# A change to a kernel

A Trainium2 kernel in raw Bass. Each change is traced through the code before it is run; then its result is given, and at the end why.

## The inputs

From the reference program:

~~~python
kernel_name = 'mk_seq_preln_d2_jaxref_r4_9aa738'
~~~

The reference program's inputs, by name, type and shape:

~~~text
L0_attn_x: float32 [4, 512, 512]
L0_attn_W_qkv: float32 [1536, 512]
L0_attn_W_o: float32 [512, 512]
L0_ffn_w1: float32 [1365, 512]
L0_ffn_w3: float32 [1365, 512]
L0_ffn_w2: float32 [512, 1365]
L1_attn_W_xproj: float32 [160, 512]
L1_attn_W_dt: float32 [512, 128]
L1_attn_b_dt: float32 [512]
L1_attn_A_log: float32 [512, 16]
L1_attn_D_param: float32 [512]
L1_ffn_ln1_w: float32 [512]
L1_ffn_ln2_w: float32 [512]
L1_ffn_kv_d_w: float32 [512, 128]
L1_ffn_q_d_w: float32 [512, 128]
L1_ffn_k_u_w: float32 [128, 256]
L1_ffn_v_u_w: float32 [128, 512]
L1_ffn_q_u_w: float32 [128, 256]
L1_ffn_rope_k_w: float32 [512, 256]
L1_ffn_rope_q_w: float32 [128, 256]
L1_ffn_o_w: float32 [512, 512]
L1_ffn_sh_gate: float32 [512, 256]
L1_ffn_sh_up: float32 [512, 256]
L1_ffn_sh_down: float32 [256, 512]
L1_ffn_r_gate: float32 [7, 512, 256]
L1_ffn_r_up: float32 [7, 512, 256]
L1_ffn_r_down: float32 [7, 256, 512]
L1_ffn_router_w: float32 [512, 7]
L1_ffn_router_b: float32 [7]
~~~

## The kernel

This version passes the check below. Parts that the changes do not touch are left out, as marked.

~~~python
from contextlib import ExitStack
import numpy as np
import concourse.bass as bass
from concourse import mybir
F32 = mybir.dt.float32
F32R = mybir.dt.float32r
BF16 = mybir.dt.bfloat16
U32 = mybir.dt.uint32
ALU = mybir.AluOpType
ACT = mybir.ActivationFunctionType
AX = mybir.AxisListType
P = 128
B, T, C = 4, 512, 512
NT = T // P
NK = C // P
# ... lines 16 to 19 left out
HID = int(2 * C * 4 / 3)
NM = -(-HID // P)
NS = 16
RANK = 128
NR = 7
NE = NR + 1
EI = 256
ESIZE = 2 * NK * EI + 2 * C
TSIZE = 2 * NK * P + C
QKV = 3 * C
SCALE = HD ** -0.5
# ... lines 31 to 77 left out
def build(nc, x_in, pack_in, packb_in, wqkv_in, tern_in, exp_in, tern_q, out):
    KB = 1024
# ... lines 80 to 98 left out
    ring = at("ring", [P, 3, ESIZE], F32, "ring")
    tern = at("tern", [P, 3, TSIZE], F32R, "tern")
    X = at("X", [P, NT, C], F32, "keep")
    ACC = at("ACC", [P, NT, C], F32, "keep", 8 * KB)
    XET = at("XET", [P, NK, T], F32, "keep", 16 * KB)
    XN = at("XN", [P, 2, C], F32, "keep", 24 * KB)
# ... lines 105 to 112 left out
    MV = small("MV", [P, NT, 2])
    RS = small("RS", [P, NT, 4])
# ... lines 115 to 118 left out
    NMX = small("NMX", [P, 4])
# ... lines 120 to 126 left out
    RT = small("RT", [P, NT, 8])
    RT2 = small("RT2", [P, NT, 8])
# ... lines 129 to 131 left out
    XNT = at("XNT", [P, NK, T], F32, "arena", 16 * KB)
# ... lines 133 to 136 left out
    AO = (at("AOA", [P, NT, C], F32, "arena", 58 * KB), at("AOD", [P, NT, C], F32, "tern"))
# ... lines 138 to 141 left out
    KVD = at("KVD", [P, T], F32, "tern", 8 * KB)
    QD = at("QD", [P, T], F32, "tern", 10 * KB)
    PD = at("PD", [P, 3, T], F32, "arena", 48 * KB)
    PTD = at("PTD", [P, 3, T], F32, "arena", 54 * KB)
# ... lines 146 to 152 left out
    DL = at("DL", [P, NK, T], F32, "arena")
    U = at("U", [P, NK, T], F32, "arena", 8 * KB)
# ... lines 155 to 157 left out
    DR = at("DR", [P, T], F32, "arena", 48 * KB)
# ... lines 159 to 161 left out
    GE = at("GE", [P, 2, 2, T], F32, "arena", 50 * KB)
    ETH = at("ETH", [P, 2, T], F32, "arena", 58 * KB)
    EG1 = at("EG1", [P, 2, T], F32, "arena", 62 * KB)
# ... lines 165 to 168 left out
    def cst(name):
        a, b = PACK[name]
        return pack[:, a:b]
    wo = cst("wo").rearrange("p (k n) -> p k n", k=NK)
    wo1 = cst("wo1").rearrange("p (k n) -> p k n", k=NK)
    wx = cst("wx").rearrange("p (k n) -> p k n", k=NK)
    wbc = cst("wbc").rearrange("p (k n) -> p k n", k=NK)
    wdt = cst("wdt")
# ... lines 177 to 180 left out
    wr = cst("wr").rearrange("p (k n) -> p k n", k=NK)
# ... lines 182 to 190 left out
    wqkv = ring[:, 0:2, :].rearrange("p s n -> p (s n)").rearrange("p (k n) -> p k n", k=NK)
# ... lines 192 to 195 left out
    with ExitStack() as ctx:
        ps = ctx.enter_context(nc.psum_tensor("ps", [P, 8, 512], F32))
        sems = []
        def sem(name):
            s = ctx.enter_context(nc.semaphore(name))
            sems.append(s.num)
            return s
        x_loaded = sem("x_loaded")
        const_loaded = sem("const_loaded")
# ... lines 205 to 210 stand in the diff
        abs_sums = sem("abs_sums")
        abs_total = sem("abs_total")
# ... lines 213 to 216 left out
        x_added = sem("x_added")
# ... lines 218 to 222 left out
        y_base = sem("y_base")
# ... lines 224 to 227 left out
        lat_copied = sem("lat_copied")
        qk_done = sem("qk_done")
        v_done = sem("v_done")
# ... lines 231 to 255 left out
        b_g = sem("b_g")
        b_hi = sem("b_hi")
        b_lo = sem("b_lo")
        b_down = sem("b_down")
        b_out = sem("b_out")
        c_dr = sem("c_dr")
        c_drs = sem("c_drs")
        c_bc = sem("c_bc")
        c_split = sem("c_split")
        c_z = sem("c_z")
        c_abs = sem("c_abs")
# ... lines 267 to 280 left out
        e_logit = sem("e_logit")
        e_zb = sem("e_zb")
        e_sig = sem("e_sig")
        e_step = sem("e_step")
        e_gate = sem("e_gate")
        e_up = sem("e_up")
        e_tanh = sem("e_tanh")
        e_g1 = sem("e_g1")
        e_ge = sem("e_ge")
        e_down = sem("e_down")
        e_acc = sem("e_acc")
# ... lines 292 to 298 left out
        def tile(i):
            return slice(i * P, (i + 1) * P)
# ... lines 301 to 304 left out
        def t_emptied(eng, key):
            eng.wait_ge(t_free[T_ENGINE[key]], T_COUNT[key])
        def pe_norm(pe, k, i):
            pe.wait_ge(n_xn, 4 * k + i + 1)
            bank = t_bank(pe, ("norm", k, i))
            for j in range(NK):
                last = pe.transpose(ps[:, bank, tile(j)], XN[:, i % 2, tile(j)], ident)
            last.then_inc(t_full, 1)
        def pe_stack(pe, s, g, i):
            pe.wait_ge(stack_ready, 2 * (NG * NT * s + NT * g + i + 1))
            bank = t_bank(pe, ("stack", s, g, i))
            for j in range(2 * GH):
                last = pe.transpose(ps[:, bank, tile(j)],
# ... lines 318 to 320 left out
        def pe_project(pe, s, w):
            for i in range(NT):
                pe.wait_ge(a_head if s == 0 else d_head, NH)
                bank = t_bank(pe, ("heads", s, i))
                for j in range(NK):
                    last = pe.transpose(ps[:, bank, tile(j)], AO[s][:, i, tile(j)], ident)
                last.then_inc(t_full, 1)
# ... lines 328 to 330 left out
        def pe_project_tile(pe, s, w, i):
            t_emptied(pe, ("heads", s, i))
# ... lines 333 to 343 stand in the diff
                    pe.wait_ge(v_copied, i - 1)
                for part in range(3):
                    bank = 2 + 3 * (i % 2) + part
                    for k in range(NK):
                        last = pe.matmul(ps[:, bank], XNT[:, k, tile(i)], wqkv[:, k, part * C:(part + 1) * C],
                                         start=(k == 0), stop=(k == NK - 1))
                    if part:
                        last.then_inc(qk_done if part == 1 else v_done, 1)
            for i in range(NT):
                pe_stack(pe, 0, 0, i)
            for h in range(NH):
# ... lines 355 to 360 left out
                for n, (unit, col, width) in enumerate(A_UNIT):
# ... lines 362 to 364 left out
                    for kt in (k for k in range(NT) if A_PLACE[k][0] == unit):
# ... lines 366 to 369 left out
                        last = pe.matmul(ps[:, 2 + u % 4, off:off + P], identb, mask_t, start=False, stop=True,
# ... lines 371 to 379 left out
        def pe_A_pv(pe, h):
# ... lines 381 to 383 left out
            for i in range(NT):
                for kt in range(i + 1):
                    col = A_PLACE[kt][1] + (i - kt) * P
# ... lines 387 to 397 stand in the diff
                if m == 0:
                    t_emptied(pe, ("norm", 1, NT - 1))
                for n in range(2):
                    if m >= 2:
                        pe.wait_ge(b_g if n else b_g1, m - 1)
                    for k in range(NK):
                        for a in range(2):
                            w = (n * NK + k) * P
                            last = pe.matmul(ps[:, h_bank(m) + n], tern[:, m % 3, w:w + P], parts[a][:, k],
                                             start=(k + a == 0), stop=(k == NK - 1 and a == 1))
                    last.then_inc(b_h3 if n else b_h1, 1)
# ... lines 409 to 414 stand in the diff
                                         tern[:, m % 3, 2 * NK * P:TSIZE],
                                         start=(m + a == 0), stop=(m == NM - 1 and a == 1),
                                         skip_group_check=True)
                last.then_inc(b_down, 1)
            up(0)
            for m in range(1, NM):
# ... lines 421 to 439 stand in the diff
                pe.wait_ge(c_relu, NK)
                pe.wait_ge(c_abs, NK)
            if n >= 2:
                pe.wait_ge(c_bu, 2 * (n - 1))
# ... lines 444 to 465 stand in the diff
                    pe.wait_ge(p_copied, i - 1)
                    pe.wait_ge(v_copied, NT + i - 1)
                b0 = 2 + 3 * (i % 2)
                pe.matmul(ps[:, b0], QD[:, tile(i)], wq, start=True, stop=True)
                pe.matmul(ps[:, b0 + 1, 0:C // 2], KVD[:, tile(i)], wk, start=True, stop=True)
                for k in range(NK):
                    last = pe.matmul(ps[:, b0 + 1, C // 2:C], XNT[:, k, tile(i)], wkr[:, k],
                                     start=(k == 0), stop=(k == NK - 1))
                last.then_inc(qk_done, 1)
                pe.matmul(ps[:, b0 + 2], KVD[:, tile(i)], wv, start=True, stop=True).then_inc(v_done, 1)
# ... lines 476 to 480 left out
            for u in range(NU + 4):
# ... lines 482 to 496 left out
                if 2 <= u < NU + 2:
# ... lines 498 to 500 left out
                    for kt in range(v % NT + 1):
                        last = pe.transpose(ps[:, bank, tile(kt)], PD[:, v % 3, tile(kt)], ident)
                    last.then_inc(t_full, 1)
                if u >= 4:
# ... lines 505 to 509 left out
                    for kt in range(i + 1):
                        last = pe.matmul(ps[:, 6 + h % 2, 33 * i:33 * i + 33], PTD[:, v % 3, tile(kt)],
                                         V1[:, kt, h], start=(kt == 0), stop=(kt == i))
                    last.then_inc(d_pv, 1)
# ... lines 514 to 525 stand in the diff
            if v >= 3:
# ... lines 527 to 543 stand in the diff
            if d >= 2:
# ... lines 545 to 574 stand in the diff
            v.bn_aggr(MV[:, i], ST6[:, i]).then_inc(n_aggr, 1)
        def v_normalize(v, k, i):
            v.wait_ge(n_rstd, 4 * k + i + 1)
            v.wait_ge(n_aggr, 4 * k + i + 1)
            n = T_INDEX["norm", k, i]
            if i >= 2:
                v.wait_ge(t_full, n - 1)
            elif k:
                v.wait_ge(t_full, T_INDEX["norm", k - 1, i + 2] + 1)
            if k == 4:
                v.tensor_scalar(XN[:, i % 2], ACC[:, i], RS[:, i, 1:2], None, ALU.mult).then_inc(n_xn, 1)
                v.wait_ge(n_xn, 4 * k + i + 1)
                v.tensor_tensor(ACC[:, i], ACC[:, i], X[:, i], ALU.add).then_inc(y_base, 1)
# ... lines 588 to 596 stand in the diff
                            ps[:, T_BANK["norm", k, i]].rearrange("p (j t) -> p j t", j=NK),
                            w.rearrange("p (j t) -> p j t", t=1).to_broadcast([P, NK, P]),
                            ALU.mult).then_inc(t_free["dve"], 1)
        def evac_stack(eng, copy, s, g, i):
# ... lines 601 to 612 left out
        def v_head(v, s, h):
# ... lines 614 to 619 left out
            v.wait_ge(recip_done, NH * s + h + 1)
# ... lines 621 to 633 stand in the diff
                    qk = ps[:, b0:b0 + 2, :].rearrange("p b (h d) -> p (b h) d", d=HD)
# ... lines 635 to 637 left out
                    v.tensor_tensor(M1[:], qk, cos_a[:, i:i + 1, :].to_broadcast([P, 32, HD]),
                                    ALU.mult).then_inc(rope_parts, 1)
                    for z in range(2):
                        v.tensor_tensor(M2[:, :, z::2], qk[:, :, 1 - z::2],
                                        sin_a[:, i:i + 1, z::2].to_broadcast([P, 32, HD // 2]),
                                        ALU.mult).then_inc(rope_parts, 1)
                    v.tensor_reduce(SS[:, i], SQ[:], AX.X, ALU.add).then_inc(ss_ready, 1)
# ... lines 645 to 662 left out
            for i in range(NT + 1):
                if i < NT:
                    v.wait_ge(proj_done, i + 1)
                    v.tensor_tensor(X[:, i], X[:, i], ps[:, 2 + i], ALU.add).then_inc(x_added, 1)
                    v.wait_ge(x_added, i + 1)
# ... lines 668 to 680 stand in the diff
                    if m >= 2:
                        v.wait_ge(b_g, m - 1)
                    v.scalar_tensor_tensor(BG1[:, m % 2], BTH[:, m % 2], 1.0, ps[:, h_bank(m)], ALU.add,
                                           ALU.mult).then_inc(b_g1, 1)
                if m:
                    j = m - 1
                    v.wait_ge(b_hi, j + 1)
                    if j >= 2:
                        v.wait_ge(b_down, j - 1)
                    v.tensor_tensor(BGL[:, j % 2], BG[:, j % 2], BGH[:, j % 2].bitcast(F32),
                                    ALU.subtract).then_inc(b_lo, 1)
                if m < NM:
# ... lines 693 to 697 left out
                    v.tensor_tensor(BG[:, m % 2], BG1[:, m % 2], ps[:, h_bank(m) + 1], ALU.mult).then_inc(b_g, 1)
            v.wait_ge(b_down, NM)
            for i in range(NT + 1):
                if i < NT:
                    v.scalar_tensor_tensor(X[:, i], ps[:, 4 + i], THR[:, 7:8], X[:, i], ALU.mult,
                                           ALU.add).then_inc(x_added, 1)
                    v.wait_ge(x_added, NT + i + 1)
# ... lines 705 to 713 stand in the diff
            v.wait_ge(c_split, 2)
            for p0 in (32, 64):
                v.tensor_copy(BCS[p0:p0 + 32], R1[p0:p0 + 32]).then_inc(c_split, 1)
            v.wait_ge(c_split, 4)
# ... lines 718 to 727 stand in the diff
            v.wait_ge(c_delta, 1)
            v.tensor_tensor(U[:], DL[:], XNT[:], ALU.mult).then_inc(c_u, 1)
        def row(n, c):
            return ps[:, 6 * (1 - n % 2) + c:6 * (1 - n % 2) + c + 1, :].to_broadcast([P, 2, T])
        def v_C_in(v, u):
            n, q = divmod(u, 2)
# ... lines 734 to 752 left out
        def v_C_steps(v):
            v_C_in(v, 0)
            for u in range(2 * NS):
                if u + 1 < 2 * NS:
                    if u:
                        v_C_out(v, u - 1)
                    v_C_in(v, u + 1)
                    v_C_scan(v, u)
                else:
                    v_C_out(v, u - 1)
                    v_C_scan(v, u)
                    v_C_out(v, u)
                yield
        def v_E_gate(v, q):
# ... lines 767 to 829 stand in the diff
                r = ps[:, b0:b0 + 2, C // 2:C].rearrange("p s (h d) -> p s h d", d=RD)
# ... lines 831 to 850 left out
            for u in range(NU + 4):
                h, i = divmod(u, NT)
                if u < NU:
# ... lines 854 to 856 left out
                    v.tensor_reduce(NMX[:, u % 4:u % 4 + 1], ps[:, 2 + u % 3, 0:(i + 1) * P], AX.X, ALU.max,
# ... lines 858 to 861 left out
                    copy_p(v, v.tensor_copy, u - 2)
# ... lines 863 to 868 stand in the diff
                    v.wait_ge(y_base, i + 1)
                    v.tensor_tensor(ACC[:, i], ACC[:, i], ps[:, 2 + i], ALU.add).then_inc(x_added, 1)
                    v.wait_ge(x_added, 2 * NT + i + 1)
                    v_stats(v, 4, i, ACC[:, i])
                if i:
                    v_normalize(v, 4, i - 1)
                    v_evac_scaled(v, 4, i - 1, XET, cst("ln2"))
        def v_route(v):
            step = [0]
            def link(ins):
                step[0] += 1
# ... lines 880 to 886 stand in the diff
            link(v.tensor_scalar(PR[:, :, 0:NR], RT2[:, :, 0:NR], 0.5, 0.5, ALU.mult, ALU.add))
            for i in range(NT):
                ins = v.max(V8[:, i], PR[:, i])
            link(ins)
            for i in range(NT):
                ins = v.max_index(I8[:, i], V8[:, i], PR[:, i])
            link(ins)
            link(v.tensor_copy(IF8[:], I8[:]))
            link(v.tensor_tensor(RSUM[:], V8[:, :, 0], V8[:, :, 1], ALU.add))
            link(v.tensor_scalar(RSUM[:], RSUM[:], 2 * SCALING, None, ALU.mult))
            link(v.reciprocal(RSUM[:], RSUM[:]))
            iota = cst("iota").rearrange("p (o e) -> p o e", o=1).to_broadcast([P, NT, 8])
            for n, r in enumerate((RT, RT2)):
                link(v.tensor_tensor(r[:], iota, IF8[:, :, n:n + 1].to_broadcast([P, NT, 8]), ALU.is_equal))
                link(v.tensor_tensor(r[:], r[:], V8[:, :, n:n + 1].to_broadcast([P, NT, 8]), ALU.mult))
            link(v.tensor_tensor(RT[:], RT[:], RT2[:], ALU.add))
            link(v.tensor_tensor(W8[:, :, 0:NR], RT[:, :, 0:NR],
                                 RSUM[:].rearrange("p (i o) -> p i o", o=1).to_broadcast([P, NT, NR]),
                                 ALU.mult))
# ... lines 906 to 912 stand in the diff
                b0 = 2 + 3 * (i % 2)
                s.wait_ge(qk_done, i + 1)
                if i:
                    s.wait_ge(ss_ready, i)
                s.activation(SQ[:], ps[:, b0:b0 + 2, :].rearrange("p b (h d) -> p (b h) d", d=HD),
                             ACT.Square).then_inc(qk_squared, 1)
                s_v(s, 0, i)
                if i:
                    s_stack(s, 0, i - 1)
            s_stack(s, 0, NT - 1)
            for i in range(2):
                s_stack(s, 1, i)
            for u in range(3 * NH):
                h = u // 3
                _, col, width = A_UNIT[u % 3]
                s.wait_ge(a_scores, u + 1)
                if h >= 2:
                    s.wait_ge(a_pv, h - 1)
                s.activation(PT[:, h % 2, col:col + width], ps[:, 2 + u % 4, 0:width], ACT.Exp,
                             scale=SCALE).then_inc(a_exp, 1)
                if u % 3 == 2:
                    for j in range(2):
                        if stack_of(h + 1, j):
                            s_stack(s, *stack_of(h + 1, j))
            for i in range(NT):
                s_copy_bank(s, ("heads", 0, i), AOT[:, :, tile(i)])
        def s_stack(s, g, i):
# ... lines 940 to 943 left out
            for z in range(2):
                st, qn = stack_parts(g, i, z)
                s.copy(st[:, :, HIGH[z]], qn).then_inc(stack_hi, 1)
# ... lines 947 to 957 stand in the diff
                    s.wait_ge(b_g1, m - 1)
                s.activation(BTH[:, m % 2], ps[:, h_bank(m)], ACT.Tanh, scale=THR[:, 6:7]).then_inc(b_tanh, 1)
                s.wait_ge(b_g, m + 1)
# ... lines 961 to 974 stand in the diff
            s.activation(U[:], U[:], ACT.Ln, bias=1.0).then_inc(c_ln, 1)
        def s_C_decay(s, u):
            n, q = divmod(u, 2)
            if u == 0:
                s.wait_ge(c_delta, 1)
                s.wait_ge(c_zero, 1)
            if u >= 2:
                s.wait_ge(c_scan, u - 1)
            for jj in range(2):
# ... lines 984 to 1006 stand in the diff
                qn = QN[:, i].rearrange("p (s h) d -> p s h d", s=2)
                for z, scale in enumerate((SCALE, 1.0)):
                    ins = s.activation(qn[:, z, :, 0:RD],
                                       ps[:, b0 + z, 0:C // 2].rearrange("p (h d) -> p h d", d=RD),
                                       ACT.Copy, scale=scale)
# ... lines 1012 to 1016 left out
            for u in range(NU + 2):
                h, i = divmod(u, NT)
                if u < NU:
# ... lines 1020 to 1022 left out
                    s.activation(PD[:, u % 3, 0:(i + 1) * P], ps[:, 2 + u % 3, 0:(i + 1) * P], ACT.Exp,
                                 bias=NMX[:, u % 4:u % 4 + 1]).then_inc(d_exp, 1)
                    if i % 2 and stack_of(h, i // 2) and T_ENGINE[("stack", 1, *stack_of(h, i // 2))] == "act":
                        evac_stack(s, s.copy, 1, *stack_of(h, i // 2))
                if u >= 2 and T_ENGINE["p", u - 2] == "act":
# ... lines 1028 to 1035 stand in the diff
                count[0] += 1
                ins.then_inc(pool_step, 1)
# ... lines 1038 to 1115 left out
        def prologue():
            with nc.Block() as block:
# ... lines 1118 to 1146 left out
                def _(v):
# ... lines 1148 to 1163 left out
                    for m in range(NM + 1):
# ... lines 1165 to 1170 left out
                        if m:
# ... lines 1172 to 1175 left out
                            for n, c in enumerate(cols):
                                v.scalar_tensor_tensor(TQ[:, j % 2, c], WT[:, j, c], THR[:, n:n + 1],
                                                       TG[:, j % 2, c], ALU.is_gt,
                                                       ALU.subtract).then_inc(quant_ready, 1)
# ... lines 1180 to 1233 stand in the diff
                    link = pool_steps(p)
                    p_A(p, link)
                    for i in range(NT):
                        p_rstd(p, link, 2, i)
                    p.wait_ge(b_down, NM)
# ... lines 1239 to 1241 left out
            clear()
        def finish():
# ... lines 1244 to 1265 stand in the diff
            step(x_rows[bass.ds(b, 1)].rearrange("o p i c -> (o p) i c"),
                 out_rows[bass.ds(b - 1, 1)].rearrange("o p i c -> (o p) i c"), True)
# ... lines 1268 to 1317 left out
    tern = np.zeros((NM, P, TSIZE), np.float32)
# ... lines 1319 to 1325 left out
    experts = np.zeros((NE, P, ESIZE), np.float32)
# ... lines 1327 to 1329 left out
        experts[e] = np.concatenate([channel_blocks(g), channel_blocks(u), channel_blocks(d)], 1)
# ... lines 1331 to 1337 left out
    tern_q = nc.dram_tensor("tern_q", (NM, P, TSIZE), F32, kind="Internal").ap()
# ... lines 1339 to 1342 left out
~~~

## The check

Each version is built for the chip and then run in the instruction-level simulator with its race detector on. The run must end, and the outputs must be finite and agree with the reference within bounds. A version can fail by a data race, a semaphore race, a deadlock, NaN or inf, wrong values, a read of memory that it has not written, or a refusal by the build. The simulator fills memory that was never written with NaN and refuses most reads of bytes that still belong to an earlier tile. The race detector takes semaphore waits and drains, with what follows from them, as order. Queue order serves between TensorE's matmuls and transposes, except in the row-tile case below; on another engine it does not order a compute instruction's write after an earlier compute instruction's read, whatever the distance. It also counts as data races, when nothing orders them, two engines on one PSUM bank and 32-partition quadrant, reads included; two matmuls from different row tiles of one tiling mode into one bank and quadrant; and two Pool instructions in which different Q7 cores both read or both write the same 16 partitions, the cores being counted from each operand's start partition. A wait on an engine's compute instruction covers its earlier compute instructions. Most reads of SBUF or PSUM bytes last written under another tensor's name are refused, padding included.

## Change 1, to the kernel above

~~~diff
--- before.py
+++ after.py
@@ -205,6 +205,7 @@
         wqkv_loaded = sem("wqkv_loaded")
         tern_loaded = [sem(f"tern_loaded{j}") for j in range(3)]
         exp_loaded = [sem(f"exp_loaded{j}") for j in range(3)]
+        next_loaded = sem("next_loaded")
         stored = sem("stored")
         quant_stored = [sem("quant_stored0"), sem("quant_stored1")]
         init_done = sem("init_done")
@@ -333,11 +334,20 @@
             for k in range(NK):
                 last = pe.matmul(ps[:, 2 + i], AOT[:, k, tile(i)], w[:, k], start=(k == 0), stop=(k == NK - 1))
             last.then_inc(proj_done, 1)
-        def pe_A(pe):
+        def pe_A(pe, experts):
+            if experts:
+                pe_logits(pe)
+                pe_E_up(pe, 0, 0)
+                pe_E_up(pe, 0, 1)
             for i in range(NT):
                 pe_norm(pe, 0, i)
+            if experts:
+                for i in range(NT):
+                    pe_E_down(pe, 0, i)
             for i in range(NT):
                 t_emptied(pe, ("norm", 0, i))
+                if i == 1 and experts:
+                    pe.wait_ge(e_acc, NT)
                 if i >= 2:
                     pe.wait_ge(rope_parts, 3 * (i - 1))
                     pe.wait_ge(qk_squared, i - 1)
@@ -387,11 +397,21 @@
                     last = pe.matmul(ps[:, 6 + h % 2, 33 * i:33 * i + 33], PT[:, h % 2, col:col + P],
                                      V1[:, kt, h], start=(kt == 0), stop=(kt == i))
             last.then_inc(a_pv, 1)
+        def e_slot(e):
+            return (e + 2) % 3
         def h_bank(m):
             return 2 * (1 - m % 2)
-        def pe_B(pe):
-            for i in range(NT):
+        def pe_B(pe, experts):
+            for i in range(2):
                 pe_norm(pe, 1, i)
+            if experts:
+                pe_E_up(pe, 1, 0)
+            for i in range(2, NT):
+                pe_norm(pe, 1, i)
+            if experts:
+                pe_E_up(pe, 1, 1)
+                for i in range(NT):
+                    pe_E_down(pe, 1, i)
             parts = (XNH, XNL)
             def up(m):
                 pe.wait_ge(tern_loaded[m % 3], 16 * (m // 3 + 1))
@@ -409,6 +429,8 @@
             def down(m):
                 pe.wait_ge(b_hi, m + 1)
                 pe.wait_ge(b_lo, m + 1)
+                if m == 0 and experts:
+                    pe.wait_ge(e_acc, 2 * NT)
                 for i in range(NT):
                     for a in range(2):
                         last = pe.matmul(ps[:, 4 + i], (BGH, BGL)[a][:, m % 2, tile(i)],
@@ -421,19 +443,36 @@
                 up(m)
                 down(m - 1)
             down(NM - 1)
-        def pe_C_prep(pe):
-            for i in range(NT):
+        def z_bank(j):
+            return (0, 1, 6, 7)[j]
+        def pe_C_prep(pe, experts):
+            if experts:
+                pe.wait_ge(b_g, NM)
+                pe_E_up(pe, 2, 0)
+            for i in range(2):
                 pe_norm(pe, 2, i)
+            if experts:
+                pe_E_gate_up(pe, 2, 1, 0)
+            for i in range(2, NT):
+                pe_norm(pe, 2, i)
+            if experts:
+                pe_E_gate_up(pe, 2, 1, 1)
             t_emptied(pe, ("norm", 2, NT - 1))
+            pe.wait_ge(x_added, 2 * NT)
             for k in range(NK):
-                last = pe.matmul(ps[:, 2], wx[:, k], XNT[:, k], start=(k == 0), stop=(k == NK - 1))
+                last = pe.matmul(ps[:, 6], wx[:, k], XNT[:, k], start=(k == 0), stop=(k == NK - 1))
             last.then_inc(c_dr, 1)
             for k in range(NK):
-                last = pe.matmul(ps[0:96, 3], wbc[:, k], XNT[:, k], start=(k == 0), stop=(k == NK - 1))
+                last = pe.matmul(ps[0:96, 7], wbc[:, k], XNT[:, k], start=(k == 0), stop=(k == NK - 1))
             last.then_inc(c_bc, 1)
             pe.wait_ge(c_drs, 1)
             for j in range(NK):
-                pe.matmul(ps[:, 4 + j], wdt[:, tile(j)], DR[:], start=True, stop=True).then_inc(c_z, 1)
+                if j == NK - 1:
+                    pe.wait_ge(c_split, 2)
+                pe.matmul(ps[:, z_bank(j)], wdt[:, tile(j)], DR[:], start=True, stop=True).then_inc(c_z, 1)
+            if experts:
+                for i in range(NT):
+                    pe_E_down(pe, 2, i)
         def pe_C_rows(pe, n):
             if n == 0:
                 pe.wait_ge(c_split, 6)
@@ -444,22 +483,34 @@
                 pe.wait_ge(c_hc, 2 * (n - 1))
             pe.matmul(ps[:, 6 * (1 - n % 2)], sel[:, n], BCS[:], start=True, stop=True).then_inc(c_rowB, 1)
             pe.matmul(ps[:, 6 * (1 - n % 2) + 1], sel[:, NS + n], BCS[:], start=True, stop=True).then_inc(c_rowC, 1)
-        def pe_C_out(pe):
+        def pe_C_out(pe, experts):
+            e = NE - 1
+            if experts:
+                for i in range(NT):
+                    pe_E_down(pe, e - 1, i)
+                pe_E_up(pe, e, 0)
             pe.wait_ge(c_yt, NK)
             for i in range(NT):
                 bank = t_bank(pe, ("y", i))
                 for j in range(NK):
                     last = pe.transpose(ps[:, bank, tile(j)], Y[:, j, tile(i)], ident)
                 last.then_inc(t_full, 1)
-        def pe_D(pe):
+                if experts and i % 2:
+                    pe_E_gate_up(pe, e, 1, i // 2)
             for i in range(NT):
                 pe_norm(pe, 3, i)
+                if experts and i % 2:
+                    pe_E_down(pe, e, i - 1)
+                    pe_E_down(pe, e, i)
+        def pe_D(pe, experts):
             t_emptied(pe, ("norm", 3, NT - 1))
             for n, w in enumerate((wkvd, wqd)):
                 for k in range(NK):
-                    last = pe.matmul(ps[:, 2 + n], w[:, k], XNT[:, k], start=(k == 0), stop=(k == NK - 1))
+                    last = pe.matmul(ps[:, 6 + n], w[:, k], XNT[:, k], start=(k == 0), stop=(k == NK - 1))
                 last.then_inc(lat_done, 1)
             pe.wait_ge(lat_copied, 2)
+            if experts:
+                pe.wait_ge(e_acc, NT * NE)
             for i in range(NT):
                 if i >= 2:
                     pe.wait_ge(rope_parts, 3 * NT + 3 * (i - 1))
@@ -514,12 +565,6 @@
             pe_project(pe, 1, wo1)
             for i in range(NT):
                 pe_norm(pe, 4, i)
-            for i in range(NT):
-                t_emptied(pe, ("norm", 4, i))
-                for k in range(NK):
-                    last = pe.matmul(ps[:, 7, 8 * i:8 * i + 8], XET[:, k, tile(i)], wr[:, k],
-                                     start=(k == 0), stop=(k == NK - 1))
-            last.then_inc(e_logit, 1)
         def copy_p(eng, copy, v):
             key = ("p", v)
             eng.wait_ge(t_full, T_INDEX[key] + 1)
@@ -527,17 +572,28 @@
                 eng.wait_ge(d_pv, v - 2)
             n = (v % NT + 1) * P
             copy(PTD[:, v % 3, 0:n], ps[:, T_BANK[key], 0:n]).then_inc(t_free[T_ENGINE[key]], 1)
+        def e_banks(e):
+            return (6, 7, 6, 7) if e < 2 else (2, 3, 4, 5)
+        def pe_logits(pe):
+            for i in range(NT):
+                for k in range(NK):
+                    last = pe.matmul(ps[:, 5, 8 * i:8 * i + 8], XET[:, k, tile(i)], wr[:, k],
+                                     start=(k == 0), stop=(k == NK - 1))
+            last.then_inc(e_logit, 1)
+        def pe_E_gate_up(pe, e, m, n):
+            q = 2 * e + m
+            if e:
+                pe.wait_ge(exp_loaded[e_slot(e)], 16 * ((e + 2) // 3))
+            if q:
+                pe.wait_ge(e_ge if n else e_g1, q)
+            for k in range(NK):
+                c = (n * NK + k) * EI + m * P
+                last = pe.matmul(ps[:, e_banks(e)[n]], ring[:, e_slot(e), c:c + P], XET[:, k],
+                                 start=(k == 0), stop=(k == NK - 1))
+            last.then_inc(e_up if n else e_gate, 1)
         def pe_E_up(pe, e, m):
-            q = 2 * e + m
-            pe.wait_ge(exp_loaded[e % 3], 16 * (e // 3 + 1))
-            for n in range(2):
-                if q:
-                    pe.wait_ge(e_ge if n else e_g1, q)
-                for k in range(NK):
-                    c = (n * NK + k) * EI + m * P
-                    last = pe.matmul(ps[:, 2 + n], ring[:, e % 3, c:c + P], XET[:, k],
-                                     start=(k == 0), stop=(k == NK - 1))
-                last.then_inc(e_up if n else e_gate, 1)
+            pe_E_gate_up(pe, e, m, 0)
+            pe_E_gate_up(pe, e, m, 1)
         def pe_E_down(pe, e, i):
             d = NT * e + i
             pe.wait_ge(e_ge, 2 * e + 2)
@@ -545,30 +601,35 @@
                 pe.wait_ge(e_acc, d - 1)
             for m in range(2):
                 c = 2 * NK * EI + m * C
-                last = pe.matmul(ps[:, 4 + d % 2], GE[:, e % 2, m, tile(i)], ring[:, e % 3, c:c + C],
-                                 start=(m == 0), stop=(m == 1))
+                last = pe.matmul(ps[:, e_banks(e)[2 + d % 2]], GE[:, e % 2, m, tile(i)],
+                                 ring[:, e_slot(e), c:c + C], start=(m == 0), stop=(m == 1))
             last.then_inc(e_down, 1)
-        def pe_CE(pe, scan, experts):
+        def pe_scan(pe, experts):
+            pe_C_rows(pe, 0)
+            for q in range(6, 14):
+                e, m = divmod(q, 2)
+                n = 2 * (q - 6)
+                pe_C_rows(pe, n + 1)
+                if experts:
+                    pe_E_up(pe, e, m)
+                if n + 2 < NS:
+                    pe_C_rows(pe, n + 2)
+                if experts and e > 3:
+                    pe_E_down(pe, e - 1, 2 * m)
+                    pe_E_down(pe, e - 1, 2 * m + 1)
+        def pe_experts(pe):
+            pe_logits(pe)
             for e in range(NE):
-                if scan:
-                    pe_C_rows(pe, 2 * e)
-                if experts:
-                    if e == 0 and scan:
-                        pe.wait_ge(c_drs, 1)
-                    pe_E_up(pe, e, 0)
-                    if e:
-                        pe_E_down(pe, e - 1, 0)
-                        pe_E_down(pe, e - 1, 1)
-                if scan:
-                    pe_C_rows(pe, 2 * e + 1)
-                if experts:
-                    if e:
-                        pe_E_down(pe, e - 1, 2)
-                        pe_E_down(pe, e - 1, 3)
-                    pe_E_up(pe, e, 1)
-            if experts:
-                for i in range(NT):
-                    pe_E_down(pe, NE - 1, i)
+                for m in range(2):
+                    if e == 1 and m == 0:
+                        pe.wait_ge(e_acc, NT)
+                    pe_E_up(pe, e, m)
+                    if e > 2:
+                        pe_E_down(pe, e - 1, 2 * m)
+                        pe_E_down(pe, e - 1, 2 * m + 1)
+                if e < 2 or e == NE - 1:
+                    for i in range(NT):
+                        pe_E_down(pe, e, i)
         def v_stats(v, k, i, src):
             v.bn_stats(ST6[:, i], src).then_inc(n_stats, 1)
             v.wait_ge(n_stats, 4 * k + i + 1)
@@ -588,9 +649,6 @@
                 return
             r = RS[:, i, 3:4] if k == 3 else RS[:, i, 1:2]
             v.tensor_scalar(XN[:, i % 2], X[:, i], MV[:, i, 0:1], r, ALU.subtract, ALU.mult).then_inc(n_xn, 1)
-            if k == 3:
-                v.tensor_scalar(ACC[:, i], X[:, i], MV[:, i, 0:1], RS[:, i, 1:2], ALU.subtract,
-                                ALU.mult).then_inc(y_base, 1)
         def v_evac_scaled(v, k, i, dst, w):
             v.wait_ge(t_full, T_INDEX["norm", k, i] + 1)
             v.tensor_tensor(dst[:, :, tile(i)],
@@ -621,13 +679,23 @@
             v.tensor_tensor(AO[s][:, :, h * HD:(h + 1) * HD], o[:, :, 0:HD],
                             DN[:, h % 2].rearrange("p (i d) -> p i d", d=1).to_broadcast([P, NT, HD]),
                             ALU.mult).then_inc(a_head if s == 0 else d_head, 1)
-        def v_A(v):
+        def v_A(v, experts):
+            if experts:
+                v_route(v)
+                v_E_gate(v, 0)
+                v_E_up(v, 0)
             v.wait_ge(x_loaded, 16)
             for i in range(NT + 1):
                 if i < NT:
                     v_stats(v, 0, i, X[:, i])
                 if i:
                     v_normalize(v, 0, i - 1)
+                if i == 2 and experts:
+                    v_E_gate(v, 1)
+                    v_E_up(v, 1)
+            if experts:
+                for i in range(NT):
+                    v_E_acc(v, 0, i)
             for i in range(NT + 1):
                 if i < NT:
                     b0 = 2 + 3 * (i % 2)
@@ -668,13 +736,19 @@
                     v_stats(v, 1, i, X[:, i])
                 if i:
                     v_normalize(v, 1, i - 1)
-        def v_B(v):
+        def v_B(v, experts):
             for i in range(NT):
                 key = ("norm", 1, i)
                 v.wait_ge(t_full, T_INDEX[key] + 1)
                 v.wait_ge(n_hi, i + 1)
                 v.tensor_tensor(XNL[:, :, tile(i)], ps[:, T_BANK[key]].rearrange("p (j t) -> p j t", j=NK),
                                 XNH[:, :, tile(i)].bitcast(F32), ALU.subtract).then_inc(t_free["dve"], 1)
+                if experts and i % 2:
+                    v_E_gate(v, 2 + i // 2)
+                    v_E_up(v, 2 + i // 2)
+            if experts:
+                for i in range(NT):
+                    v_E_acc(v, 1, i)
             for m in range(NM + 1):
                 if m < NM:
                     v.wait_ge(b_tanh, m + 1)
@@ -705,9 +779,12 @@
                     v_stats(v, 2, i, X[:, i])
                 if i:
                     v_normalize(v, 2, i - 1)
-        def v_C_prep(v):
+                if i == 2 and experts:
+                    v_E_gate(v, 4)
+                    v_E_up(v, 4)
+        def v_C_prep(v, experts):
             v.wait_ge(c_bc, 1)
-            rows = ps[0:96, 3]
+            rows = ps[0:96, 7]
             v.tensor_copy(BCS[:], rows).then_inc(c_split, 1)
             v.wait_ge(c_split, 1)
             v.tensor_tensor(R1[:], rows, BCS[:], ALU.subtract).then_inc(c_split, 1)
@@ -718,10 +795,16 @@
             v.tensor_tensor(R1[64:96], R1[64:96], BCS[64:96], ALU.subtract).then_inc(c_split, 1)
             v.wait_ge(c_split, 5)
             v.tensor_copy(BCS[64:96], R1[64:96]).then_inc(c_split, 1)
+            if experts:
+                v_E_gate(v, 5)
+                v_E_up(v, 5)
             for j in range(NK):
                 v.wait_ge(c_abs, j + 1)
-                v.tensor_scalar(DL[:, j], ps[:, 4 + j], cst("bdt")[:, j:j + 1], 0.0, ALU.add,
+                v.tensor_scalar(DL[:, j], ps[:, z_bank(j)], cst("bdt")[:, j:j + 1], 0.0, ALU.add,
                                 ALU.max).then_inc(c_relu, 1)
+            if experts:
+                for i in range(NT):
+                    v_E_acc(v, 2, i)
             v.wait_ge(c_ln, 1)
             v.wait_ge(c_relu, NK)
             v.tensor_tensor(DL[:], DL[:], U[:], ALU.add).then_inc(c_delta, 1)
@@ -767,63 +850,82 @@
             v.wait_ge(e_tanh, q + 1)
             if q >= 2:
                 v.wait_ge(e_ge, q - 1)
-            v.scalar_tensor_tensor(EG1[:, q % 2], ETH[:, q % 2], 1.0, ps[:, 2], ALU.add,
-                                   ALU.mult).then_inc(e_g1, 1)
+            v.scalar_tensor_tensor(EG1[:, q % 2], ETH[:, q % 2], 1.0, ps[:, e_banks(q // 2)[0]],
+                                   ALU.add, ALU.mult).then_inc(e_g1, 1)
         def v_E_up(v, q):
             e, m = divmod(q, 2)
             v.wait_ge(e_up, q + 1)
             v.wait_ge(e_g1, q + 1)
             if e >= 2:
                 v.wait_ge(e_down, NT * (e - 1))
-            v.tensor_tensor(GE[:, e % 2, m], EG1[:, q % 2], ps[:, 3], ALU.mult).then_inc(e_ge, 1)
+            v.tensor_tensor(GE[:, e % 2, m], EG1[:, q % 2], ps[:, e_banks(e)[1]], ALU.mult).then_inc(e_ge, 1)
         def v_E_acc(v, e, i):
             d = NT * e + i
             v.wait_ge(e_down, d + 1)
             if e:
                 v.wait_ge(e_acc, d - NT + 1)
             w = W8[:, i, 7:8] if e == 0 else W8[:, i, e - 1:e]
-            v.scalar_tensor_tensor(ACC[:, i], ps[:, 4 + d % 2], w, ACC[:, i], ALU.mult,
+            v.scalar_tensor_tensor(ACC[:, i], ps[:, e_banks(e)[2 + d % 2]], w, ACC[:, i], ALU.mult,
                                    ALU.add).then_inc(e_acc, 1)
-        def v_CE(v, scan, experts):
-            steps = v_C_steps(v) if scan else iter([None] * 32)
-            for e in range(NE):
+        def v_scan(v, experts):
+            steps = v_C_steps(v)
+            for q in range(6, 14):
+                e, m = divmod(q, 2)
+                next(steps)
                 next(steps)
                 if experts:
-                    v_E_gate(v, 2 * e)
+                    v_E_gate(v, q)
                 next(steps)
                 if experts:
-                    v_E_up(v, 2 * e)
-                    if e:
-                        v_E_acc(v, e - 1, 0)
-                        v_E_acc(v, e - 1, 1)
+                    v_E_up(v, q)
+                    if e > 3:
+                        v_E_acc(v, e - 1, 2 * m)
                 next(steps)
-                if experts:
-                    if e:
-                        v_E_acc(v, e - 1, 2)
-                        v_E_acc(v, e - 1, 3)
-                    v_E_gate(v, 2 * e + 1)
-                next(steps)
-                if experts:
-                    v_E_up(v, 2 * e + 1)
-            if experts:
-                for i in range(NT):
-                    v_E_acc(v, NE - 1, i)
-        def v_C_end(v):
+                if experts and e > 3:
+                    v_E_acc(v, e - 1, 2 * m + 1)
+        def v_experts(v):
+            v_route(v)
+            for e in range(NE):
+                for m in range(2):
+                    v_E_gate(v, 2 * e + m)
+                    v_E_up(v, 2 * e + m)
+                    if e > 2:
+                        v_E_acc(v, e - 1, 2 * m)
+                        v_E_acc(v, e - 1, 2 * m + 1)
+                if e < 2 or e == NE - 1:
+                    for i in range(NT):
+                        v_E_acc(v, e, i)
+        def v_C_end(v, experts):
+            e = NE - 1
+            if experts:
+                v_E_acc(v, e - 1, 0)
+                v_E_acc(v, e - 1, 1)
             for j in range(NK):
                 v.wait_ge(c_y, 2 * NS - 1 + j // 2)
                 v.scalar_tensor_tensor(Y[:, j], XNT[:, j], cst("dpar")[:, j:j + 1], Y[:, j], ALU.mult,
                                        ALU.add).then_inc(c_yt, 1)
+            if experts:
+                v_E_acc(v, e - 1, 2)
+                v_E_acc(v, e - 1, 3)
+                v_E_gate(v, 2 * e)
+                v_E_up(v, 2 * e)
             for i in range(NT + 1):
                 if i < NT:
                     v.wait_ge(t_full, T_INDEX["y", i] + 1)
                     v.tensor_tensor(X[:, i], X[:, i], ps[:, T_BANK["y", i]], ALU.add).then_inc(t_free["dve"], 1)
                     t_emptied(v, ("y", i))
                     v_stats(v, 3, i, X[:, i])
+                if i == 3 and experts:
+                    v_E_gate(v, 2 * e + 1)
+                    v_E_up(v, 2 * e + 1)
                 if i:
                     v_normalize(v, 3, i - 1)
-        def v_D(v):
             for i in range(NT):
                 v_evac_scaled(v, 3, i, XNT, cst("ln1"))
+                if experts and i % 2:
+                    v_E_acc(v, e, i - 1)
+                    v_E_acc(v, e, i)
+        def v_D(v, experts):
             for i in range(NT):
                 b0 = 2 + 3 * (i % 2)
                 v.wait_ge(p_copied, i + 1)
@@ -863,6 +965,11 @@
                 if h >= 2 and i == 0:
                     v_head(v, 1, h - 2)
             v_head(v, 1, NH - 1)
+            if experts:
+                v.wait_ge(stored, 16)
+            for i in range(NT):
+                v.tensor_scalar(ACC[:, i], X[:, i], MV[:, i, 0:1], RS[:, i, 1:2], ALU.subtract,
+                                ALU.mult).then_inc(y_base, 1)
             for i in range(NT + 1):
                 if i < NT:
                     v.wait_ge(proj_done, NT + i + 1)
@@ -880,7 +987,7 @@
                 ins.then_inc(e_step, 1)
                 v.wait_ge(e_step, step[0])
             v.wait_ge(e_logit, 1)
-            lg = ps[:, 7, 0:8 * NT].rearrange("p (i e) -> p i e", e=8)
+            lg = ps[:, 5, 0:8 * NT].rearrange("p (i e) -> p i e", e=8)
             v.tensor_tensor(RT[:], lg, cst("rb").rearrange("p (o e) -> p o e", o=1).to_broadcast([P, NT, 8]),
                             ALU.add).then_inc(e_zb, 1)
             v.wait_ge(e_sig, 1)
@@ -906,7 +1013,19 @@
         def s_copy_bank(s, key, dst):
             s.wait_ge(t_full, T_INDEX[key] + 1)
             s.copy(dst, ps[:, T_BANK[key]].rearrange("p (j t) -> p j t", j=NK)).then_inc(t_free["act"], 1)
-        def s_A(s):
+        def s_tanh(s, q):
+            s.wait_ge(e_gate, q + 1)
+            if q >= 2:
+                s.wait_ge(e_g1, q - 1)
+            s.activation(ETH[:, q % 2], ps[:, e_banks(q // 2)[0]], ACT.Tanh, scale=0.5).then_inc(e_tanh, 1)
+        def s_route(s):
+            s.wait_ge(e_zb, 1)
+            s.activation(RT2[:], RT[:], ACT.Tanh, scale=0.5).then_inc(e_sig, 1)
+        def s_A(s, experts):
+            if experts:
+                s_route(s)
+                s_tanh(s, 0)
+                s_tanh(s, 1)
             for i in range(NT):
                 s_copy_bank(s, ("norm", 0, i), XNT[:, :, tile(i)])
             for i in range(NT):
@@ -947,11 +1066,13 @@
         def s_v(s, k, i):
             s.wait_ge(v_done, NT * k + i + 1)
             s.copy(V1[:, i, :, 0:HD], ps[:, 4 + 3 * (i % 2)].rearrange("p (h d) -> p h d", d=HD)).then_inc(v_copied, 1)
-        def s_B(s):
+        def s_B(s, experts):
             for i in range(NT):
                 key = ("norm", 1, i)
                 s.wait_ge(t_full, T_INDEX[key] + 1)
                 s.copy(XNH[:, :, tile(i)], ps[:, T_BANK[key]].rearrange("p (j t) -> p j t", j=NK)).then_inc(n_hi, 1)
+                if experts and i % 2:
+                    s_tanh(s, 2 + i // 2)
             for m in range(NM):
                 s.wait_ge(b_h1, m + 1)
                 if m >= 2:
@@ -961,14 +1082,18 @@
                 if m >= 2:
                     s.wait_ge(b_down, m - 1)
                 s.copy(BGH[:, m % 2], BG[:, m % 2]).then_inc(b_hi, 1)
-        def s_C_prep(s):
+        def s_C_prep(s, experts):
+            if experts:
+                s_tanh(s, 4)
             for i in range(NT):
                 s_copy_bank(s, ("norm", 2, i), XNT[:, :, tile(i)])
+                if experts and i == 1:
+                    s_tanh(s, 5)
             s.wait_ge(c_dr, 1)
-            s.copy(DR[:], ps[:, 2]).then_inc(c_drs, 1)
+            s.copy(DR[:], ps[:, 6]).then_inc(c_drs, 1)
             for j in range(NK):
                 s.wait_ge(c_z, j + 1)
-                s.activation(U[:, j], ps[:, 4 + j], ACT.Abs, bias=cst("bdt")[:, j:j + 1]).then_inc(c_abs, 1)
+                s.activation(U[:, j], ps[:, z_bank(j)], ACT.Abs, bias=cst("bdt")[:, j:j + 1]).then_inc(c_abs, 1)
             s.wait_ge(c_abs, NK)
             s.activation(U[:], U[:], ACT.Exp, scale=-1.0).then_inc(c_exp, 1)
             s.wait_ge(c_exp, 1)
@@ -984,23 +1109,25 @@
                 j = 2 * q + jj
                 s.activation(DA[:, u % 2, jj, 1:T], DL[:, j, 1:T], ACT.Exp,
                              scale=AN[:, j * NS + n:j * NS + n + 1]).then_inc(c_da, 1)
-        def s_CE(s, scan, experts):
-            for e in range(NE):
-                for m in range(2):
-                    for w in range(2):
-                        if scan:
-                            s_C_decay(s, 4 * e + 2 * m + w)
-                        if experts and w == 0:
-                            q = 2 * e + m
-                            s.wait_ge(e_gate, q + 1)
-                            if q >= 2:
-                                s.wait_ge(e_g1, q - 1)
-                            s.activation(ETH[:, q % 2], ps[:, 2], ACT.Tanh, scale=0.5).then_inc(e_tanh, 1)
+        def s_scan(s, experts):
+            for q in range(6, 14):
+                u = 4 * (q - 6)
+                for w in range(4):
+                    s_C_decay(s, u + w)
+                    if w == 1 and experts:
+                        s_tanh(s, q)
+            if experts:
+                s_tanh(s, 14)
+                s_tanh(s, 15)
+        def s_experts(s):
+            s_route(s)
+            for q in range(2 * NE):
+                s_tanh(s, q)
         def s_D(s):
             s.wait_ge(lat_done, 1)
-            s.copy(KVD[:], ps[:, 2]).then_inc(lat_copied, 1)
+            s.copy(KVD[:], ps[:, 6]).then_inc(lat_copied, 1)
             s.wait_ge(lat_done, 2)
-            s.copy(QD[:], ps[:, 3]).then_inc(lat_copied, 1)
+            s.copy(QD[:], ps[:, 7]).then_inc(lat_copied, 1)
             for i in range(NT):
                 b0 = 2 + 3 * (i % 2)
                 s.wait_ge(qk_done, NT + i + 1)
@@ -1028,8 +1155,6 @@
                     copy_p(s, s.copy, u - 2)
             for i in range(NT):
                 s_copy_bank(s, ("heads", 1, i), AOT[:, :, tile(i)])
-            s.wait_ge(e_zb, 1)
-            s.activation(RT2[:], RT[:], ACT.Tanh, scale=0.5).then_inc(e_sig, 1)
         def pool_steps(p):
             count = [0]
             def link(ins):
@@ -1180,54 +1305,62 @@
                     v.wait_ge(an_exp, 1)
                     v.tensor_scalar(AN[:], AN[:], -1.0, None, ALU.mult)
             clear()
+        def load_tern(sp, m):
+            if m >= 3:
+                sp.wait_ge(b_down, m - 2)
+            sp.dma_start(tern[:, m % 3].bitcast(F32), tern_q[m]).then_inc(tern_loaded[m % 3], 16)
+        def load_expert(sp, e):
+            if e >= 3:
+                sp.wait_ge(e_down, NT * (e - 2))
+            sp.dma_start(ring[:, e_slot(e)], exp_in[e]).then_inc(exp_loaded[e_slot(e)], 16)
         def step(x_batch, out_batch, experts):
             with nc.Block() as block:
                 @block.sync
                 def _(sp):
                     sp.dma_start(X[:], x_batch).then_inc(x_loaded, 16)
-                    for m in range(NM):
-                        if m >= 3:
-                            sp.wait_ge(b_down, m - 2)
-                        sp.dma_start(tern[:, m % 3].bitcast(F32), tern_q[m]).then_inc(tern_loaded[m % 3], 16)
-                        if m == 2 and experts:
-                            sp.wait_ge(v_done, NT)
-                            for e in range(3):
-                                sp.dma_start(ring[:, e], exp_in[e]).then_inc(exp_loaded[e], 16)
+                    for m in range(3):
+                        load_tern(sp, m)
                     if experts:
-                        for e in range(3, NE):
-                            sp.wait_ge(e_down, NT * (e - 2))
-                            sp.dma_start(ring[:, e % 3], exp_in[e]).then_inc(exp_loaded[e % 3], 16)
-                        sp.wait_ge(e_down, NT * NE)
-                        sp.dma_start(wqkv[:], wqkv_in.rearrange("p (k n) -> p k n", k=NK)).then_inc(wqkv_loaded, 16)
+                        sp.wait_ge(v_done, NT)
+                        for e in range(1, 4):
+                            load_expert(sp, e)
+                    for m in range(3, NM):
+                        load_tern(sp, m)
+                        if experts and m == 3:
+                            load_expert(sp, 4)
+                    if experts:
+                        for e in range(5, NE):
+                            load_expert(sp, e)
                         sp.wait_ge(e_acc, NT * NE)
                         sp.dma_start(out_batch, ACC[:]).then_inc(stored, 16)
+                        sp.dma_start(wqkv[:], wqkv_in.rearrange("p (k n) -> p k n", k=NK)).then_inc(wqkv_loaded, 16)
+                    sp.dma_start(ring[:, e_slot(0)], exp_in[0]).then_inc(next_loaded, 16)
+                    sp.wait_ge(next_loaded, 16)
+                    if experts:
                         sp.wait_ge(stored, 16)
                         sp.wait_ge(wqkv_loaded, 16)
                 @block.tensor
                 def _(pe):
-                    pe_A(pe)
-                    pe_B(pe)
-                    pe_C_prep(pe)
-                    pe_CE(pe, True, experts)
-                    pe_C_out(pe)
-                    pe_D(pe)
+                    pe_A(pe, experts)
+                    pe_B(pe, experts)
+                    pe_C_prep(pe, experts)
+                    pe_scan(pe, experts)
+                    pe_C_out(pe, experts)
+                    pe_D(pe, experts)
                 @block.vector
                 def _(v):
-                    v_A(v)
-                    v_B(v)
-                    v_C_prep(v)
-                    v_CE(v, True, experts)
-                    if experts:
-                        v.wait_ge(stored, 16)
-                    v_C_end(v)
-                    v_D(v)
-                    v_route(v)
+                    v_A(v, experts)
+                    v_B(v, experts)
+                    v_C_prep(v, experts)
+                    v_scan(v, experts)
+                    v_C_end(v, experts)
+                    v_D(v, experts)
                 @block.scalar
                 def _(s):
-                    s_A(s)
-                    s_B(s)
-                    s_C_prep(s)
-                    s_CE(s, True, experts)
+                    s_A(s, experts)
+                    s_B(s, experts)
+                    s_C_prep(s, experts)
+                    s_scan(s, experts)
                     s_D(s)
                 @block.gpsimd
                 def _(p):
@@ -1244,22 +1377,20 @@
             with nc.Block() as block:
                 @block.sync
                 def _(sp):
-                    for e in range(NE):
-                        if e >= 3:
-                            sp.wait_ge(e_down, NT * (e - 2))
-                        sp.dma_start(ring[:, e % 3], exp_in[e]).then_inc(exp_loaded[e % 3], 16)
+                    for e in range(1, NE):
+                        load_expert(sp, e)
                     sp.wait_ge(e_acc, NT * NE)
                     sp.dma_start(out_rows[B - 1], ACC[:]).then_inc(stored, 16)
                     sp.wait_ge(stored, 16)
                 @block.tensor
                 def _(pe):
-                    pe_CE(pe, False, True)
+                    pe_experts(pe)
                 @block.vector
                 def _(v):
-                    v_CE(v, False, True)
+                    v_experts(v)
                 @block.scalar
                 def _(s):
-                    s_CE(s, False, True)
+                    s_experts(s)
         prologue()
         step(x_rows[0], None, False)
         with nc.Fori(1, B) as b:
~~~

### Trace

1. The diff, in order.
 - New semaphore `next_loaded`, made by `sem()`.
 - `pe_A`, `pe_B`, `pe_C_prep`, `pe_C_out`, `pe_D` take `experts`. Router and expert work for the previous batch spreads over A, B, C, the scan and C_out. `e_slot(e) = (e + 2) % 3` picks the ring slot.
 - dr/bc move to banks 6, 7, z to 0, 1, 6, 7, lat to 6, 7, logits to 5. Experts 0 and 1 use banks 6, 7 and later ones 2 to 5.
 - The `y_base` write of `ACC` moves to the end of D, behind `stored`.
 - Routing moves to the start of the next step or to `finish`. SP reorders its loads and fetches expert 0 into slot 2.

2. Ring contents. Slots for e = 0..7 are 2,0,1,2,0,1,2,0. `wqkv` is `ring[:, 0:2]`, so expert 0 in slot 2 never meets it. Wait counts `16 * ((e + 2) // 3)`: e=1,2,3 give 16; e=4,5,6 give 32; e=7 gives 48. Slot 0 receives experts 1, 4, 7, so 16/32/48 are right. Slots 1 and 2 give 16, 32. Expert 0 has no wait, but `sp.wait_ge(next_loaded, 16)` ends the preceding block.

3. Are slots overwritten while read? Experts 1 and 2 follow `v_done` ≥ 4, which the last QKV matmul reaches. `load_expert` waits `NT * (e - 2)`: e=3 waits 4 (expert 0, slot 2), e=4 waits 8 (expert 1, slot 0), e=7 waits 20 (expert 4, slot 0). The closing loads of `wqkv` and expert 0 follow `e_acc` 32, hence every down matmul. Two loads of one slot are never in flight together.

4. Stage A banks. Logits go to bank 5; gate/up for q=0,1 to 6, 7. At q=1 PE waits `e_g1` 1 and `e_ge` 1, so the DVE reads are over. Down d=0 needs `e_ge` 2; d=2 needs `e_acc` 1, d=3 needs 2. QKV tile 0 uses 2, 3, 4; tile 1 uses 5, 6, 7 and first meets `pe.wait_ge(e_acc, NT)`. That also covers the router's bank 5 read, since DVE accumulates only after routing.

5. Can A lock up? ACT runs `s_route`, tanh 0, tanh 1, then the norm copies; both gates precede `pe_norm(0, …)` on PE. DVE gives `e_g1` 1 and `e_ge` 1 before it waits for X, so PE's second up pair proceeds. DVE's q=1 work needs no transpose. No cycle.

6. Stage B. Gate/up for q=2 writes 6, 7, last used by attention's PV; `pe_project` has waited `a_head` ≥ NH. ACT reaches tanh 2 after copying norm 1, which PE transposes before `pe_E_up(pe, 1, 0)`. DVE's q=2 work sits after its second XNL, before norm 2 is needed. q=3 needs `e_g1` 3, already supplied. B's downs into 4..7 wait `e_acc` 8. `load_tern(3)` and expert 4 wait only on earlier PE work.

7. C_prep. `b_g` ≥ 11 frees banks 2, 3 (h_bank(10)=2). Gate q=4 precedes norm 0; ACT's tanh 4 comes first; DVE does q=4 at i=2 before `v_normalize(v, 2, 1)`, needing nothing later. `x_added` 8 frees 4..7 before dr into 6. z into bank 6 waits `c_drs`; z into 7 waits `c_split` 2, after both reads of `rows`. z into 0, 1 follows the norm copies, as far as the left-out bank table shows. `v_C_prep` waits `c_abs`, so ACT and DVE never read a z bank at once. Rows 0 waits `c_relu` and `c_abs` NK, and rows 1 follows on PE.

8. Scan order, DVE against PE.
 - q=6: DVE step 1 needs rows 1, already issued. E_up(3,0) needs `e_g1` and `e_ge` 6, met in C_prep. Step 3 needs rows 2, which needs the output of u=1, made in step 2.
 - q=8: rows 6 needs u=9 out, issued in step 10, before `v_E_acc(3, 0)`. Down (3,0) follows with `e_ge` 8 and `e_acc` 11.
 - q=13: steps 28 to 31 finish 32 steps; downs (5,2), (5,3) bring `e_down` to 24. It closes.

9. C_out. DVE accumulates d=24, 25 before waiting for `c_y`; PE's d=27 needs `e_acc` 26, so it passes. Gate q=14 and its up precede the y transposes; q=15 gate comes after y1, its up after y3, and DVE does q=15 after y3. Norms 0 and 1, then d=28, 29 (`e_acc` 27, 28); norms 2 and 3 need evacuations 0 and 1, which DVE issues first. d=31 needs `e_acc` 30, supplied by the first pair. Transpose order stays y then norm 3, so `T_INDEX` still fits.

10. D. Lat in 6, 7 is copied by ACT before `lat_copied` 2; QKV in 2..7 follows `e_acc` 32. `PD`, `PTD` alias `GE`, `ETH`, but every write derives from PE work past that wait.

11. Is late `y_base` still reading k=3 values? `MV` and `RS` are rewritten only by stats 4, after `v.wait_ge(y_base, i + 1)`; Pool's write follows `n_aggr`. `X` is not altered in D. `stored` ≥ 16 precedes the overwrite of `ACC`, and the output DMA follows all accumulations. `XET` is rewritten after `e_up` 16 was awaited.

12. Does routing data survive? `XET`, `ACC` and `X` are separate "keep" buffers. `W8` is rewritten only at the next step, with `link` waits before accumulation. In `finish`, e=1 waits `e_acc` 4; the downs for 2..6 run one expert late; the last runs directly. All 32 accumulations are made.

13. Arena overlap. `GE` (50–58 KB), `ETH` (58–62), `EG1` (62–66) now live in A, B and C_prep. `AOA` (58–66) is written after expert 0 and read by PE before expert 1's tanh. `XNT` (16–24) and `DR` (48–50) are clear. The addresses of the B buffers, `R1` and `BCS` are left out, so an overlap there cannot be ruled out or shown.

14. Weighing. No printed line gives a cycle, unordered pair or wrong count. The riskiest new access is tile 1 of QKV writing banks 5–7, closed by `pe.wait_ge(e_acc, NT)`; the moved z write into bank 7 is closed by `pe.wait_ge(c_split, 2)`. The remaining doubt is the unprinted arena layout. The forecast is a pass.

Verdict before the run: it passes the check (chance of passing: 77 in 100).

### Result

The version passed the check.

## Why change 1 passed

A near version failed with a data race:

~~~text
PsumBankConflict: PSUM bank conflict (core 0): Activation READ(ps) and the earlier PE WRITE(ps) both use PSUM bank 6, partitions 0-31, and nothing orders them: the earlier instruction is PE instruction #6843 and engine Activation is only synchronized with PE instructions through #6837.
Prior Instruction I-11037 :  PE Matmult out=[dt.float32@ps_set+3072:[[4096, 128], [1, 512]]] in=[dt.float32@ring_51_set+8704:[[9216, 128], [1, 512]], dt.float32@GE_109_set+512:[[2048, 128], [1, 128]]] start_tensor_calc=False stop_tensor_calc=True tile_size=(128, 128) tile_position=(0, 0)  update:S[e_down]++1
[cut]
~~~

From that version to this one:

~~~diff
--- before.py
+++ after.py
@@ -622,10 +622,13 @@
             for e in range(NE):
                 for m in range(2):
+                    if e == 1 and m == 0:
+                        pe.wait_ge(e_acc, NT)
                     pe_E_up(pe, e, m)
-                    if e:
+                    if e > 2:
                         pe_E_down(pe, e - 1, 2 * m)
                         pe_E_down(pe, e - 1, 2 * m + 1)
-            for i in range(NT):
-                pe_E_down(pe, NE - 1, i)
+                if e < 2 or e == NE - 1:
+                    for i in range(NT):
+                        pe_E_down(pe, e, i)
         def v_stats(v, k, i, src):
             v.bn_stats(ST6[:, i], src).then_inc(n_stats, 1)
@@ -887,9 +890,10 @@
                     v_E_gate(v, 2 * e + m)
                     v_E_up(v, 2 * e + m)
-                    if e:
+                    if e > 2:
                         v_E_acc(v, e - 1, 2 * m)
                         v_E_acc(v, e - 1, 2 * m + 1)
-            for i in range(NT):
-                v_E_acc(v, NE - 1, i)
+                if e < 2 or e == NE - 1:
+                    for i in range(NT):
+                        v_E_acc(v, e, i)
         def v_C_end(v, experts):
             e = NE - 1
~~~

Bank reuse in `finish` is the tightest place. `e_banks` returns `(6, 7, 6, 7)` for `e < 2`, so gate and even downs share bank 6, up and odd downs bank 7.

In the near version, expert 0's first downs were issued after `pe_E_up(pe, 1, 0)`. The message shows a PE write at offset 3072 (bank 6), reading `ring` at 8704 (slot 2, m=1) and `GE` at 512: `pe_E_down(pe, 0, 0)`, second matmul. ACT was synchronized through #6837; four up matmuls and two down matmuls reach #6843. The reader is therefore likely `s_tanh(s, 2)`, ordered only by `e_gate`.

This version runs all four downs of experts 0 and 1 directly after that expert's ups, under `if e < 2 or e == NE - 1:`. Each down waits `e_ge` ≥ 2e+2; DVE's chain through `e_g1` and `e_tanh` puts the gate and up reads before it. `pe.wait_ge(e_acc, NT)` then keeps expert 1's up off banks whose downs DVE still reads. From expert 2 the banks are 2 to 5, so a late down is safe. In the steps, A's QKV wait on `e_acc` does the same before B.

The rule, from the message and the PSUM skill page: two engines on one bank and quadrant need an order, reads included.

On a chip. No chip run of this version is shown, and a pass in the simulator leaves that open.

The trace in hindsight. The forecast was right, but only step 12 touched the place the near version broke: it counted "in finish, e=1 waits e_acc 4" without saying that downs share banks 6 and 7 with gate and up. Step 14 ranked QKV tile 1 riskiest; that edge does hold.

Step 7, "before `v_normalize(v, 2, 1)`", is false: the q=4 block at `i == 2` follows that call. It still closes, since PE's q=5 gate comes after norms 0 and 1.

Step 3, "follow `e_acc` 32", is false for the first step, where `experts` is False: expert 0's load has no such wait, and nothing there reads slot 2.

Step 7's banks 0 and 1, step 8's `c_hc` and step 13's arena rested on left-out lines; the pass settles these for the simulator.

To carry over. When a change lets two kinds of matmul output share PSUM banks, check every caller's issue order, the drain path included: each reader of the old output must be awaited before the next writer.
